# Batched issue of the indirect table gathers on the GpSimd queue, with completion waits between batches

A Trainium2 kernel in raw Bass, reviewed for correctness before it was run.

## The reference

~~~python
import numpy as np
import jax
import jax.numpy as jnp
def _softmax(x, axis=-1):
    return jax.nn.softmax(x, axis=axis)
def _gelu(x):
    return jax.nn.gelu(x, approximate=True)
def _silu(x):
    return jax.nn.silu(x)
def _sigmoid(x):
    return jax.nn.sigmoid(x)
def _layernorm(x, axis=-1, eps=1e-05):
    m = jnp.mean(x, axis=axis, keepdims=True)
    v = jnp.var(x, axis=axis, keepdims=True)
    return (x - m) / jnp.sqrt(v + eps)
def _scatter_add(tgt, idx, src, axis=0):
    return tgt.at[idx].add(src)
def _segment_sum(src, seg, n):
    return jax.ops.segment_sum(src, seg, n)
kernel_name = 'mk_dlrm_tower_d1_rec_r8_107fd1'
def setup_inputs(seed: int=0):
    np.random.seed(seed)
    _w = jnp.asarray
    def _rec_inputs():
        import jax
        import jax.numpy as jnp
        _tk = jax.random.key(seed)
        dense_ctx = jax.random.normal(jax.random.fold_in(_tk, 190), (2048, 16), jnp.float32)
        ids = jnp.stack([jax.random.randint(jax.random.fold_in(_tk, 200 + f), (2048,), 0, v, jnp.int32) for f, v in enumerate([125000, 1250, 1000, 1000, 1000, 1000, 1250, 1250, 1250, 1000, 1000, 1250, 1000, 125000, 12500, 1250, 1250, 12500, 125000, 1000, 1250, 1000, 12500, 12500, 1250, 1250, 1000, 1250, 1250, 1250, 1250, 1250, 12500, 1250, 1000, 1250, 1000, 12500, 12500])], axis=1)
        tbl_0 = 0.05 * jax.random.normal(jax.random.fold_in(_tk, 500 + 0), (125000, 64), jnp.float32)
        tbl_1 = 0.05 * jax.random.normal(jax.random.fold_in(_tk, 500 + 1), (1250, 64), jnp.float32)
        tbl_2 = 0.05 * jax.random.normal(jax.random.fold_in(_tk, 500 + 2), (1000, 64), jnp.float32)
        tbl_3 = 0.05 * jax.random.normal(jax.random.fold_in(_tk, 500 + 3), (1000, 64), jnp.float32)
        tbl_4 = 0.05 * jax.random.normal(jax.random.fold_in(_tk, 500 + 4), (1000, 64), jnp.float32)
        tbl_5 = 0.05 * jax.random.normal(jax.random.fold_in(_tk, 500 + 5), (1000, 64), jnp.float32)
        tbl_6 = 0.05 * jax.random.normal(jax.random.fold_in(_tk, 500 + 6), (1250, 64), jnp.float32)
        tbl_7 = 0.05 * jax.random.normal(jax.random.fold_in(_tk, 500 + 7), (1250, 64), jnp.float32)
        tbl_8 = 0.05 * jax.random.normal(jax.random.fold_in(_tk, 500 + 8), (1250, 64), jnp.float32)
        tbl_9 = 0.05 * jax.random.normal(jax.random.fold_in(_tk, 500 + 9), (1000, 64), jnp.float32)
        tbl_10 = 0.05 * jax.random.normal(jax.random.fold_in(_tk, 500 + 10), (1000, 64), jnp.float32)
        tbl_11 = 0.05 * jax.random.normal(jax.random.fold_in(_tk, 500 + 11), (1250, 64), jnp.float32)
        tbl_12 = 0.05 * jax.random.normal(jax.random.fold_in(_tk, 500 + 12), (1000, 64), jnp.float32)
        tbl_13 = 0.05 * jax.random.normal(jax.random.fold_in(_tk, 500 + 13), (125000, 64), jnp.float32)
        tbl_14 = 0.05 * jax.random.normal(jax.random.fold_in(_tk, 500 + 14), (12500, 64), jnp.float32)
        tbl_15 = 0.05 * jax.random.normal(jax.random.fold_in(_tk, 500 + 15), (1250, 64), jnp.float32)
        tbl_16 = 0.05 * jax.random.normal(jax.random.fold_in(_tk, 500 + 16), (1250, 64), jnp.float32)
        tbl_17 = 0.05 * jax.random.normal(jax.random.fold_in(_tk, 500 + 17), (12500, 64), jnp.float32)
        tbl_18 = 0.05 * jax.random.normal(jax.random.fold_in(_tk, 500 + 18), (125000, 64), jnp.float32)
        tbl_19 = 0.05 * jax.random.normal(jax.random.fold_in(_tk, 500 + 19), (1000, 64), jnp.float32)
        tbl_20 = 0.05 * jax.random.normal(jax.random.fold_in(_tk, 500 + 20), (1250, 64), jnp.float32)
        tbl_21 = 0.05 * jax.random.normal(jax.random.fold_in(_tk, 500 + 21), (1000, 64), jnp.float32)
        tbl_22 = 0.05 * jax.random.normal(jax.random.fold_in(_tk, 500 + 22), (12500, 64), jnp.float32)
        tbl_23 = 0.05 * jax.random.normal(jax.random.fold_in(_tk, 500 + 23), (12500, 64), jnp.float32)
        tbl_24 = 0.05 * jax.random.normal(jax.random.fold_in(_tk, 500 + 24), (1250, 64), jnp.float32)
        tbl_25 = 0.05 * jax.random.normal(jax.random.fold_in(_tk, 500 + 25), (1250, 64), jnp.float32)
        tbl_26 = 0.05 * jax.random.normal(jax.random.fold_in(_tk, 500 + 26), (1000, 64), jnp.float32)
        tbl_27 = 0.05 * jax.random.normal(jax.random.fold_in(_tk, 500 + 27), (1250, 64), jnp.float32)
        tbl_28 = 0.05 * jax.random.normal(jax.random.fold_in(_tk, 500 + 28), (1250, 64), jnp.float32)
        tbl_29 = 0.05 * jax.random.normal(jax.random.fold_in(_tk, 500 + 29), (1250, 64), jnp.float32)
        tbl_30 = 0.05 * jax.random.normal(jax.random.fold_in(_tk, 500 + 30), (1250, 64), jnp.float32)
        tbl_31 = 0.05 * jax.random.normal(jax.random.fold_in(_tk, 500 + 31), (1250, 64), jnp.float32)
        tbl_32 = 0.05 * jax.random.normal(jax.random.fold_in(_tk, 500 + 32), (12500, 64), jnp.float32)
        tbl_33 = 0.05 * jax.random.normal(jax.random.fold_in(_tk, 500 + 33), (1250, 64), jnp.float32)
        tbl_34 = 0.05 * jax.random.normal(jax.random.fold_in(_tk, 500 + 34), (1000, 64), jnp.float32)
        tbl_35 = 0.05 * jax.random.normal(jax.random.fold_in(_tk, 500 + 35), (1250, 64), jnp.float32)
        tbl_36 = 0.05 * jax.random.normal(jax.random.fold_in(_tk, 500 + 36), (1000, 64), jnp.float32)
        tbl_37 = 0.05 * jax.random.normal(jax.random.fold_in(_tk, 500 + 37), (12500, 64), jnp.float32)
        tbl_38 = 0.05 * jax.random.normal(jax.random.fold_in(_tk, 500 + 38), (12500, 64), jnp.float32)
        _rk = jax.random.fold_in(_tk, 7)
        W_top1 = 0.0833333 * jax.random.normal(jax.random.fold_in(_tk, 801), (144, 512), jnp.float32)
        W_top2 = 0.0441942 * jax.random.normal(jax.random.fold_in(_tk, 802), (512, 256), jnp.float32)
        W_top3 = 0.0625 * jax.random.normal(jax.random.fold_in(_tk, 803), (256, 1), jnp.float32)
        b_top1 = jnp.zeros((512,), jnp.float32)
        b_top2 = jnp.zeros((256,), jnp.float32)
        return (dense_ctx, ids, tbl_0, tbl_1, tbl_2, tbl_3, tbl_4, tbl_5, tbl_6, tbl_7, tbl_8, tbl_9, tbl_10, tbl_11, tbl_12, tbl_13, tbl_14, tbl_15, tbl_16, tbl_17, tbl_18, tbl_19, tbl_20, tbl_21, tbl_22, tbl_23, tbl_24, tbl_25, tbl_26, tbl_27, tbl_28, tbl_29, tbl_30, tbl_31, tbl_32, tbl_33, tbl_34, tbl_35, tbl_36, tbl_37, tbl_38, W_top1, b_top1, W_top2, b_top2, W_top3)
    dense_ctx, ids, tbl_0, tbl_1, tbl_2, tbl_3, tbl_4, tbl_5, tbl_6, tbl_7, tbl_8, tbl_9, tbl_10, tbl_11, tbl_12, tbl_13, tbl_14, tbl_15, tbl_16, tbl_17, tbl_18, tbl_19, tbl_20, tbl_21, tbl_22, tbl_23, tbl_24, tbl_25, tbl_26, tbl_27, tbl_28, tbl_29, tbl_30, tbl_31, tbl_32, tbl_33, tbl_34, tbl_35, tbl_36, tbl_37, tbl_38, W_top1, b_top1, W_top2, b_top2, W_top3 = _rec_inputs()
    def _L0_rec_setup():
        import jax, jax.numpy as jnp
        import numpy as np
        B, F, E, UNITS = (1024, 39, 64, 128)
        key = jax.random.key(seed)
        k1, k2 = jax.random.split(key)
        embeds = jax.random.normal(k1, (B, F, E), dtype=jnp.float32)
        inner_w = jax.random.normal(k2, (UNITS, F), dtype=jnp.float32) * (2.0 / (UNITS + F)) ** 0.5
        return {'embeds': embeds, 'inner_w': inner_w}
    _L0_rec_all = _L0_rec_setup()
    _L0_rec_in = {k: v for k, v in _L0_rec_all.items() if k in ('inner_w',)}
    del _L0_rec_all
    return {'dense_ctx': dense_ctx, 'ids': ids, 'tbl_0': tbl_0, 'tbl_1': tbl_1, 'tbl_2': tbl_2, 'tbl_3': tbl_3, 'tbl_4': tbl_4, 'tbl_5': tbl_5, 'tbl_6': tbl_6, 'tbl_7': tbl_7, 'tbl_8': tbl_8, 'tbl_9': tbl_9, 'tbl_10': tbl_10, 'tbl_11': tbl_11, 'tbl_12': tbl_12, 'tbl_13': tbl_13, 'tbl_14': tbl_14, 'tbl_15': tbl_15, 'tbl_16': tbl_16, 'tbl_17': tbl_17, 'tbl_18': tbl_18, 'tbl_19': tbl_19, 'tbl_20': tbl_20, 'tbl_21': tbl_21, 'tbl_22': tbl_22, 'tbl_23': tbl_23, 'tbl_24': tbl_24, 'tbl_25': tbl_25, 'tbl_26': tbl_26, 'tbl_27': tbl_27, 'tbl_28': tbl_28, 'tbl_29': tbl_29, 'tbl_30': tbl_30, 'tbl_31': tbl_31, 'tbl_32': tbl_32, 'tbl_33': tbl_33, 'tbl_34': tbl_34, 'tbl_35': tbl_35, 'tbl_36': tbl_36, 'tbl_37': tbl_37, 'tbl_38': tbl_38, 'W_top1': W_top1, 'b_top1': b_top1, 'W_top2': W_top2, 'b_top2': b_top2, 'W_top3': W_top3, 'L0_rec_inner_w': _L0_rec_in['inner_w']}
def reference(dense_ctx, ids, tbl_0, tbl_1, tbl_2, tbl_3, tbl_4, tbl_5, tbl_6, tbl_7, tbl_8, tbl_9, tbl_10, tbl_11, tbl_12, tbl_13, tbl_14, tbl_15, tbl_16, tbl_17, tbl_18, tbl_19, tbl_20, tbl_21, tbl_22, tbl_23, tbl_24, tbl_25, tbl_26, tbl_27, tbl_28, tbl_29, tbl_30, tbl_31, tbl_32, tbl_33, tbl_34, tbl_35, tbl_36, tbl_37, tbl_38, W_top1, b_top1, W_top2, b_top2, W_top3, L0_rec_inner_w):
    import jax
    import jax.numpy as jnp
    def _L0_rec_ref(embeds, inner_w):
        import jax, jax.numpy as jnp
        import numpy as np
        B, F, E, UNITS = (1024, 39, 64, 128)
        delta = jnp.einsum('uf,bfe->bue', inner_w, embeds)
        lp = jnp.sum(delta * delta, axis=-1)
        return lp
    e = jnp.stack([tbl_0[ids[:, 0]], tbl_1[ids[:, 1]], tbl_2[ids[:, 2]], tbl_3[ids[:, 3]], tbl_4[ids[:, 4]], tbl_5[ids[:, 5]], tbl_6[ids[:, 6]], tbl_7[ids[:, 7]], tbl_8[ids[:, 8]], tbl_9[ids[:, 9]], tbl_10[ids[:, 10]], tbl_11[ids[:, 11]], tbl_12[ids[:, 12]], tbl_13[ids[:, 13]], tbl_14[ids[:, 14]], tbl_15[ids[:, 15]], tbl_16[ids[:, 16]], tbl_17[ids[:, 17]], tbl_18[ids[:, 18]], tbl_19[ids[:, 19]], tbl_20[ids[:, 20]], tbl_21[ids[:, 21]], tbl_22[ids[:, 22]], tbl_23[ids[:, 23]], tbl_24[ids[:, 24]], tbl_25[ids[:, 25]], tbl_26[ids[:, 26]], tbl_27[ids[:, 27]], tbl_28[ids[:, 28]], tbl_29[ids[:, 29]], tbl_30[ids[:, 30]], tbl_31[ids[:, 31]], tbl_32[ids[:, 32]], tbl_33[ids[:, 33]], tbl_34[ids[:, 34]], tbl_35[ids[:, 35]], tbl_36[ids[:, 36]], tbl_37[ids[:, 37]], tbl_38[ids[:, 38]]], axis=1)
    z = _L0_rec_ref(e, L0_rec_inner_w)
    z = z.reshape(z.shape[0], -1)
    h = jnp.concatenate([z, dense_ctx], axis=1)
    h = jnp.maximum(h @ W_top1 + b_top1, 0.0)
    h = jnp.maximum(h @ W_top2 + b_top2, 0.0)
    y = h @ W_top3
    return y
_drawn_inputs = setup_inputs
def setup_inputs(seed=0):
    import zlib
    import numpy as np
    out = dict(_drawn_inputs(seed))
    spreads = {'b_top1': (0.0, 0.344), 'b_top2': (0.0, 0.1)}
    factors = {'tbl_0': 7.667,
     'tbl_1': 6.316,
     'tbl_2': 7.191,
     'tbl_3': 8.0,
     'tbl_4': 6.245,
     'tbl_5': 7.473,
     'tbl_6': 6.799,
     'tbl_7': 6.71,
     'tbl_8': 6.822,
     'tbl_9': 7.213,
     'tbl_10': 6.627,
     'tbl_11': 7.554,
     'tbl_12': 7.503,
     'tbl_13': 8.0,
     'tbl_14': 7.05,
     'tbl_15': 6.046,
     'tbl_16': 6.225,
     'tbl_17': 7.23,
     'tbl_18': 6.545,
     'tbl_19': 8.0,
     'tbl_20': 6.564,
     'tbl_21': 7.459,
     'tbl_22': 6.405,
     'tbl_23': 6.855,
     'tbl_24': 6.506,
     'tbl_25': 7.432,
     'tbl_26': 6.481,
     'tbl_27': 5.987,
     'tbl_28': 7.94,
     'tbl_29': 6.66,
     'tbl_30': 8.0,
     'tbl_31': 6.829,
     'tbl_32': 7.129,
     'tbl_33': 6.942,
     'tbl_34': 6.631,
     'tbl_35': 7.569,
     'tbl_36': 6.833,
     'tbl_37': 7.87,
     'tbl_38': 7.973}
    for name, (base, spread) in spreads.items():
        noise = np.random.default_rng([zlib.crc32(name.encode()), seed]).standard_normal(out[name].shape)
        drawn = base * np.exp(spread * noise) if base else spread * noise
        out[name] = jnp.asarray(drawn.astype(out[name].dtype))
    for name, factor in factors.items():
        out[name] = (out[name] * factor).astype(out[name].dtype)
    return out
~~~

## The kernel before

This version passed the check below.

~~~python
from contextlib import ExitStack
import concourse.bass as bass
import numpy as np
from concourse import mybir
F32 = mybir.dt.float32
BF16 = mybir.dt.bfloat16
F16 = mybir.dt.float16
F32R = mybir.dt.float32r
I32 = mybir.dt.int32
ALU = mybir.AluOpType
ACT = mybir.ActivationFunctionType
AX = mybir.AxisListType
P = 128
B, F, E, U = 2048, 39, 64, 128
D, H1, H2 = 16, 512, 256
TB = 128
NB = 2 * TB
STEPS = B // NB
KP = 125
WIDE = (slice(0, 112), slice(112, KP))
PAIR_CH = [8] * 6 + [10] * 3
PAIRS = len(PAIR_CH)
N_ONEHOT = 2 * PAIRS
PARTS = 3
GROUPS = [(0, 1), (2, 3), (4, 5), (6, 7), (8,)]
NG = len(GROUPS)
GROUP_OF = {k: g for g, pairs in enumerate(GROUPS) for k in pairs}
IDS_PARTS = (slice(0, 12), slice(12, N_ONEHOT))
IDS_LAST_GROUP = (2, NG - 1)
GATHERS = F - N_ONEHOT
J = 3
EG = 22
PITCH = J * EG
KT = J * F
UG = 4
UNITS = 6
WIDTH = [min(UG, EG - UG * u) for u in range(UNITS)]
ROWS_J = [J] * (UNITS - 1) + [2]
QUADS = 16
XS = 3
STACKED_BY = [3 * 16] * UNITS
STACKED_IN = [sum(STACKED_BY[k::XS]) for k in range(XS)]
SQUARES = QUADS // 2
SUMS = QUADS // 4
L = 2 * QUADS
START = -6.5
JOBS = [("look", (n // 2, n % 2), -3.9 + 1.5 * n) for n in range(2 * PAIRS)]
JOBS += [("mlp", part, at) for part, at in enumerate((22.3, 23, 23.8, 24.6))]
assert len(JOBS) % 2 == 0
UNIT_AT = [QUADS * h + 3 * u for h in range(2) for u in range(UNITS)]
TURN_AT = [at - 6 for at in UNIT_AT]
HIGH_LAG = 0.3
STACK_HIGH_LAG = 0.5
STACK_TOP_LAG = 0.9
LOW_LAG = 0.5
STACK_LOW_LAG = 0.8
JOB_LAG = 0.4
FILL_LAG = 0.6
READ_LAG = -0.2
HOT_AT = [(-9.5, -8.5), (-0.5, 0.7), (4, 5), (9.5, 10.5), (15.5, 16.5)]
IDS_AT = (6, 17.5)
LOOKS = 2 * PAIRS
MLP_READS = [2, 4, 6, 7]
MLPS = MLP_READS[-1]
def mlp_jobs(s):
    for n, (kind, part, at) in enumerate(JOBS):
        if kind == "mlp":
            yield n, at - 20 if isinstance(s, int) and s == STEPS - 1 else at
def timetable(rows, s):
    steps = [(at + k * L, k, name, n) for k in (-1, 0, 1) for at, name, n in rows(s + k)
             if START <= at + k * L < START + L]
    return [step[1:] for step in sorted(steps, key=lambda step: step[0])]
def build(nc, tables, ids, ids_by_field, ids16, dense_t, w_t, w1, b1, w2, b2, w3, out):
    with ExitStack() as ctx:
        def sb(name, shape, dt):
            return ctx.enter_context(nc.sbuf_tensor(name, shape, dt))
        def pb(name, shape, dt):
            return ctx.enter_context(nc.psum_tensor(name, shape, dt))
        def sem(name):
            return ctx.enter_context(nc.semaphore(name))
        x_all = sb("x_all", [P, 4, F * PITCH], F32)
        x = [x_all[:, k, :] for k in range(4)]
        x_slots = [t.rearrange("p (f c) -> p f c", c=PITCH) for t in x]
        sq_all = sb("sq_all", [P, 2, TB * 16], F32)
        sq = [sq_all[:, k, :].rearrange("p (b e) -> p b e", e=16) for k in range(2)]
        in_x = x_all[0:KP, 2:4, :].rearrange("p k c -> p (k c)")
        in_sq = sq_all[0:KP, :, :].rearrange("p k c -> p (k c)")
        STAGE = 2 * 10 * E
        homes = [in_x[:, k * STAGE:] for k in range(4)] + [in_sq[:, k * STAGE:] for k in range(3)]
        home_of = [0, 1, 2, 3, 4, 5, 6, 4, 5]
        stage = [homes[home_of[k]][:, 0:2 * ch * E].rearrange("p (q c e) -> p q c e", q=2, c=ch)
                 for k, ch in enumerate(PAIR_CH)]
        idx = [sb(f"idx{k}", [P, F], I32) for k in range(4)]
        idh = sb("idh", [KP, N_ONEHOT, NB], F16)
        onehot = [sb("onehot0", [KP, 8 * 4 * NB], BF16), sb("onehot1", [KP, 10 * 4 * NB], BF16)]
        hot_of = [onehot[g % 2][:, 0:PAIR_CH[pairs[0]] * 2 * len(pairs) * NB]
                  .rearrange("p (c q b) -> p c q b", c=PAIR_CH[pairs[0]], b=NB) for g, pairs in enumerate(GROUPS)]
        table = [sb(f"table{k}", [KP, 2, ch, PARTS, E], BF16) for k, ch in enumerate(PAIR_CH)]
        row_no = {ch: sb(f"row_no{ch}", [KP, ch], F32) for ch in sorted(set(PAIR_CH))}
        xh = [sb(f"xh{k}", [KT, TB * UG], F32R) for k in range(2)]
        xl = [sb(f"xl{k}", [KT, TB * UG], F32R) for k in range(2)]
        xs = [sb(f"xs{k}", [KT, J, TB * UG], F32R) for k in range(XS)]
        ws_f = sb("ws_f", [KT, U], F32)
        ws = sb("ws", [KT, U], F32R)
        ident = sb("ident", [P, P], F32)
        ones = sb("ones", [P, P], F32)
        zp = sb("zp", [P, TB, SUMS], F32)
        z = [sb(f"z{k}", [P, NB], F32) for k in range(2)]
        dense_f = sb("dense_f", [P, NB], F32)
        dense = sb("dense", [P, NB], F32R)
        y = sb("y", [1, NB], F32)
        w1z = sb("w1z", [P, H1], F32)
        w1d = sb("w1d", [P, H1], F32R)
        w2s = sb("w2s", [P, H1 // P, H2], F32)
        w3s = sb("w3s", [P, H2 // P], F32)
        b1s = sb("b1s", [P, H1 // P], F32)
        b2s = sb("b2s", [P, H2 // P], F32)
        h1 = sb("h1", [P, H1 // P, NB], F32)
        w1d_f = h1[:, 0:2, :].rearrange("p k c -> p (k c)")
        h2 = sb("h2", [P, H2 // P, NB], F32)
        ids_f = onehot[1][0:N_ONEHOT, 0:2 * B].bitcast(I32)
        ids_h = h1[0:N_ONEHOT, :, :].rearrange("p k c -> p (k c)").bitcast(F16)
        delta = [pb(f"delta{k}", [P, 2, TB, UG], F32) for k in range(2)]
        turned = [pb(f"turned{k}", [P, TB * UG], F32) for k in range(2)]
        side = [pb(f"side{k}", [P, 512], F32) for k in range(2)]
        idx_in = [sem(f"idx_in{k}") for k in range(4)]
        gathered = [sem(f"gathered{k}") for k in range(4)]
        ids_raw_in = sem("ids_raw_in")
        ids_half = sem("ids_half")
        ids16_out = sem("ids16_out")
        ids_in = [sem(f"ids_in{part}") for part in range(2)]
        tables_in = [sem(f"tables_in{k}") for k in range(PAIRS)]
        ws_in = sem("ws_in")
        w1d_in = sem("w1d_in")
        dense_in = sem("dense_in")
        rest_in = sem("rest_in")
        bias_in = sem("bias_in")
        stored = sem("stored")
        pads_zero = sem("pads_zero")
        ones_set = sem("ones_set")
        dense_zero = sem("dense_zero")
        w1d_zero = sem("w1d_zero")
        ident_set = sem("ident_set")
        rows_set = sem("rows_set")
        part1 = sem("part1")
        rest1 = sem("rest1")
        part2 = sem("part2")
        split = sem("split")
        hot = sem("hot")
        looked = sem("looked")
        filled = sem("filled")
        turned_up = sem("turned_up")
        xh_ready = sem("xh_ready")
        xl_ready = sem("xl_ready")
        stacked = [sem(f"stacked{k}") for k in range(XS)]
        dense_high = sem("dense_high")
        dense_low = sem("dense_low")
        w_high = sem("w_high")
        w_low = sem("w_low")
        projected = sem("projected")
        squared = sem("squared")
        summed = sem("summed")
        z_ready = sem("z_ready")
        mlp_done = sem("mlp_done")
        mlp_read = sem("mlp_read")
        out_row = out.rearrange("b o -> o b")
        at_units = lambda s: s * 2 * UNITS
        at_quads = lambda s: s * 2 * QUADS
        at_looks = lambda s: (s + 1) * LOOKS
        at_groups = lambda s: (s + 1) * NG
        at_mlps = lambda s: (s - 1) * 4
        at_reads = lambda s: (s - 1) * MLPS
        def in_range(s, first=0, last=STEPS - 1):
            return not isinstance(s, int) or first <= s <= last
        def wait(eng, semaphore, value):
            if not isinstance(value, int) or value > 0:
                eng.wait_ge(semaphore, value)
        def wait_stacked(eng, s, h, u):
            if u < 0:
                u += UNITS
                h -= 1
            if isinstance(s, int) and 2 * s + h < 0:
                return
            eng.wait_ge(stacked[u % XS], (s * 2 + h) * STACKED_IN[u % XS] + sum(STACKED_BY[u % XS:u + 1:XS]))
        def wait_projected(eng, s, h, u):
            if u < 0:
                u += UNITS
                h -= 1
            if isinstance(s, int) and 2 * s + h < 0:
                return
            eng.wait_ge(projected, at_quads(s) + QUADS * h + min(3 * u + 3, QUADS))
        def supersteps(eng, step, first, last):
            assert (last - first) % 2 == 1
            with eng.Fori(0, (last - first + 1) // 2) as i:
                for k in range(2):
                    step(i * 2 + (first + k), (first + k) % 2)
        with nc.Block() as block:
            @block.sync
            def _(sp):
                def load_idx(s, k):
                    sp.dma_start(idx[k][:, :], ids[bass.ds((s * 2 + k % 2) * TB, TB), :]).then_inc(idx_in[k], 16)
                def load_ids(s, part):
                    fields = IDS_PARTS[part]
                    src = ids16[bass.ds(s, 1), fields, :].rearrange("s f b -> (s f b)")
                    for rows in WIDE:
                        sp.dma_start(idh[rows, fields, :].rearrange("p f b -> p (f b)"),
                                     src.partition_broadcast(rows.stop - rows.start)).then_inc(ids_in[part], 16)
                def load_dense(s):
                    for i in range(4):
                        sp.dma_start(dense_f[32 * i:32 * i + D, :], dense_t[:, bass.ds((s - 1) * NB, NB)]).then_inc(dense_in, 16)
                def stack_high(s, h, u):
                    sp.wait_ge(xh_ready, at_units(s) + UNITS * h + u + 1)
                    sp.nop(nofuse=True)
                    wait_projected(sp, s, h, u - XS)
                    w = TB * WIDTH[u]
                    sp.dma_start(xs[u % XS][F:2 * F, :, 0:w].bitcast(F32),
                                 xh[u % 2][:, 0:w].bitcast(F32)).then_inc(stacked[u % XS], 16)
                def stack_low(s, h, u):
                    sp.wait_ge(xl_ready, at_units(s) + UNITS * h + u + 1)
                    w = TB * WIDTH[u]
                    sp.dma_start(xs[u % XS][2 * F:3 * F, :, 0:w].bitcast(F32),
                                 xl[u % 2][:, 0:w].bitcast(F32)).then_inc(stacked[u % XS], 16)
                load_idx(0, 0)
                load_idx(0, 1)
                for k, ch in enumerate(PAIR_CH):
                    if k >= 7:
                        sp.wait_ge(split, k - 3 + 1)
                    for q in range(2):
                        for rows in WIDE:
                            sp.dma_start(stage[k][rows, q, :, :], tables[2 * k + q].rearrange("(p c) e -> p c e", c=ch)[rows, :, :]).then_inc(tables_in[k], 16)
                    if k == 3:
                        for i in range(3):
                            sp.dma_start(ws_f[F * i:F * i + F, :], w_t).then_inc(ws_in, 16)
                load_idx(1, 2)
                load_idx(1, 3)
                sp.wait_ge(hot, 3)
                load_ids(1, 0)
                sp.wait_ge(w1d_zero, 1)
                for i in range(4):
                    sp.dma_start(w1d_f[32 * i:32 * i + D, :], w1[P:P + D, :]).then_inc(w1d_in, 16)
                sp.wait_ge(hot, NG)
                load_ids(1, 1)
                sp.dma_start(w1z[:, :], w1[0:P, :]).then_inc(rest_in, 16)
                sp.dma_start(w2s[:, :, :], w2.rearrange("(k p) n -> p k n", p=P)).then_inc(rest_in, 16)
                with nc.allow_non_contiguous_dma(reason="small vectors, once"):
                    sp.dma_start(w3s[:, :], w3.rearrange("(k p) o -> p (k o)", p=P)).then_inc(rest_in, 16)
                    sp.dma_start(b1s[:, :], b1.rearrange("(k p) -> p k", p=P)).then_inc(bias_in, 16)
                    sp.dma_start(b2s[:, :], b2.rearrange("(k p) -> p k", p=P)).then_inc(bias_in, 16)
                def rows(s):
                    todo = []
                    if in_range(s):
                        todo += [(at + STACK_HIGH_LAG, "stack high", U) for U, at in enumerate(TURN_AT)]
                        todo += [(at + STACK_LOW_LAG, "stack low", U) for U, at in enumerate(TURN_AT)]
                    if in_range(s, last=STEPS - 3):
                        todo += [(QUADS * h - 5, "idx", h) for h in range(2)]
                        todo += [(IDS_AT[part], "ids", part) for part in range(2)]
                    if in_range(s, first=1, last=STEPS):
                        todo += [(-6.4, "dense", 0)]
                    return todo
                def step(s, p):
                    for k, name, n in timetable(rows, s):
                        if name == "stack high":
                            stack_high(s + k, n // UNITS, n % UNITS)
                        elif name == "stack low":
                            stack_low(s + k, n // UNITS, n % UNITS)
                        elif name == "idx":
                            slot = 2 * ((p + k) % 2) + n
                            sp.wait_ge(gathered[slot], (s + k - (p + k) % 2 + 2) * (8 * GATHERS))
                            sp.nop(nofuse=True)
                            load_idx(s + k + 2, slot)
                        elif name == "ids":
                            sp.wait_ge(hot, at_groups(s + k) + IDS_LAST_GROUP[n] + 1)
                            sp.nop(nofuse=True)
                            load_ids(s + k + 2, n)
                        else:
                            wait(sp, dense_low, s + k - 1)
                            sp.nop(nofuse=True)
                            load_dense(s + k)
                sp.wait_ge(dense_zero, 1)
                step(0, 0)
                step(1, 1)
                supersteps(sp, step, 2, STEPS - 3)
                step(STEPS - 2, 0)
                step(STEPS - 1, 1)
                step(STEPS, 0)
                sp.wait_ge(stored, 16 * STEPS)
            @block.gpsimd
            def _(pool):
                def gather(s, p, first=False):
                    for h in range(2):
                        k = 2 * p + h
                        if not first:
                            pool.wait_ge(turned_up, at_units(s - 2) + UNITS * (h + 1))
                        pool.wait_ge(idx_in[k], 16 if first else s * 8 + (16 - 8 * p))
                        if not first:
                            pool.nop(nofuse=True)
                        for f in range(N_ONEHOT, F):
                            pool.indirect_dma_start(
                                x_slots[k][:, f, 0:E], None, tables[f],
                                bass.IndirectOffsetOnAxis(idx[k][:, f:f + 1], 0),
                            ).then_inc(gathered[k], 16)
                for ch, rows in row_no.items():
                    pool.iota(rows[:, :], [[1, ch]], base=0, channel_multiplier=ch,
                              allow_small_or_imprecise_dtypes=True).then_inc(rows_set, 1)
                pool.wait_ge(ones_set, 1)
                pool.affine_select(ident[:, :], ones[:, :], [[-1, P]], ALU.is_equal, 0.0,
                                   base=0, channel_multiplier=1).then_inc(ident_set, 1)
                gather(0, 0, first=True)
                pool.wait_ge(split, 4)
                pool.wait_ge(ids16_out, 16)
                gather(1, 1, first=True)
                supersteps(pool, gather, 2, STEPS - 1)
            @block.tensor
            def _(pe):
                def free_bank(s, n):
                    known = isinstance(s, int)
                    for back in range(3):
                        for m in reversed(range(n if back == 0 else len(JOBS))):
                            kind, what = JOBS[m][:2]
                            there = not known or (s - back >= 1 if kind == "mlp" else -1 <= s - back < STEPS - 1)
                            if m % 2 == n % 2 and there:
                                if kind == "look":
                                    pe.wait_ge(filled, at_looks(s - back) + 2 * what[0] + what[1] + 1)
                                else:
                                    pe.wait_ge(mlp_read, at_reads(s - back) + MLP_READS[what])
                                return
                def look_up(s, n, k, h):
                    free_bank(s, n)
                    g = GROUP_OF[k]
                    if h == 0:
                        pe.wait_ge(hot, at_groups(s) + g + 1)
                    if isinstance(s, int) and s == -1 and h == 0:
                        pe.wait_ge(split, k + 1)
                    for q in range(2):
                        for c in range(PAIR_CH[k]):
                            mm = pe.matmul(side[n % 2][:, q * PARTS * E:(q + 1) * PARTS * E],
                                           hot_of[g][:, c, 2 * (k - GROUPS[g][0]) + q, h * TB:(h + 1) * TB],
                                           table[k][:, q, c, :, :].rearrange("p r e -> p (r e)"),
                                           start=c == 0, stop=c == PAIR_CH[k] - 1)
                    mm.then_inc(looked, 1)
                def mlp(s, n, part, p):
                    if part == 0:
                        pe.wait_ge(z_ready, 2 * s)
                        pe.wait_ge(dense_low, s)
                    free_bank(s, n)
                    bank = side[n % 2]
                    if part < 2:
                        for m in range(2):
                            cols = slice((2 * part + m) * P, (2 * part + m + 1) * P)
                            o = bank[:, m * NB:(m + 1) * NB]
                            pe.matmul(o, w1z[:, cols], z[1 - p][:, :], start=True, stop=False)
                            mm = pe.matmul(o, w1d[:, cols], dense[:, :], start=False, stop=True)
                    elif part == 2:
                        for m in range(2):
                            for k in range(H1 // P):
                                if m == 0:
                                    pe.wait_ge(mlp_read, at_reads(s) + k + 1)
                                mm = pe.matmul(bank[:, m * NB:(m + 1) * NB], w2s[:, k, m * P:(m + 1) * P],
                                               h1[:, k, :], start=k == 0, stop=k == H1 // P - 1)
                    else:
                        for k in range(H2 // P):
                            pe.wait_ge(mlp_read, at_reads(s) + MLP_READS[1] + k + 1)
                            mm = pe.matmul(bank[0:1, 0:NB], w3s[:, k:k + 1], h2[:, k, :],
                                           start=k == 0, stop=k == H2 // P - 1)
                    mm.then_inc(mlp_done, 1)
                def transpose(s, h, u, p):
                    k = 2 * p + h
                    if u == 0:
                        pe.wait_ge(gathered[k], (s - p + 2) * (8 * GATHERS))
                        pe.wait_ge(filled, at_looks(s) + h - 1)
                    wait(pe, xl_ready, at_units(s) + UNITS * h + u - 1)
                    o = turned[u % 2][0:KT, 0:TB * WIDTH[u]].rearrange("p (b g) -> p b g", g=WIDTH[u])
                    for g in range(WIDTH[u]):
                        e0 = UG * u + g
                        mm = pe.transpose(o[:, :, g], x[k][:, e0:e0 + EG * (KT - 1) + 1:EG], ident[:, :])
                    mm.then_inc(turned_up, 1)
                def project(s, h, n):
                    u = min(n // 3, UNITS - 1)
                    if n % 3 == 0:
                        wait_stacked(pe, s, h, u)
                    if n % 2 == 0:
                        wait(pe, squared, (s * 2 + h) * SQUARES + n // 2 - 1)
                    o = delta[n // 2 % 2][:, n % 2, :, :]
                    if n < QUADS - 1:
                        mm = pe.matmul(o.rearrange("p b g -> p (b g)"), ws[:, :], xs[u % XS][:, n % 3, :], start=True, stop=True)
                    else:
                        for j in range(2):
                            mm = pe.matmul(o[:, :, 2 * j:2 * j + 2], ws[:, :],
                                           xs[u % XS][:, j, 0:2 * TB].rearrange("p (b g) -> p b g", g=2), start=True, stop=True)
                    mm.then_inc(projected, 1)
                def rows(s):
                    todo = []
                    if in_range(s):
                        todo += [(at, "transpose", U) for U, at in enumerate(TURN_AT)]
                        todo += [(n, "project", n) for n in range(2 * QUADS)]
                    if in_range(s, last=STEPS - 2):
                        todo += [(at + JOB_LAG, "look up", n) for n, (kind, _, at) in enumerate(JOBS) if kind == "look"]
                    if in_range(s, first=1, last=STEPS):
                        todo += [(at + JOB_LAG, "mlp", n) for n, at in mlp_jobs(s)]
                    return todo
                def step(s, p):
                    for k, name, n in timetable(rows, s):
                        if name == "transpose":
                            transpose(s + k, n // UNITS, n % UNITS, (p + k) % 2)
                        elif name == "project":
                            project(s + k, n // QUADS, n % QUADS)
                        elif name == "look up":
                            look_up(s + k, n, *JOBS[n][1])
                        else:
                            mlp(s + k, n, JOBS[n][1], (p + k) % 2)
                pe.wait_ge(ident_set, 1)
                for n, (kind, what, _) in enumerate(JOBS):
                    if kind == "look":
                        look_up(-1, n, *what)
                pe.wait_ge(pads_zero, 2)
                pe.wait_ge(w_low, 1)
                step(0, 0)
                pe.wait_ge(pads_zero, 4)
                pe.wait_ge(w_low, 3)
                pe.wait_ge(rest_in, 16 * 3)
                step(1, 1)
                supersteps(pe, step, 2, STEPS - 3)
                step(STEPS - 2, 0)
                step(STEPS - 1, 1)
                step(STEPS, 0)
            @block.scalar
            def _(act):
                def high_half(s, h, u):
                    act.wait_ge(turned_up, at_units(s) + UNITS * h + u + 1)
                    wait_stacked(act, s, h, u - 2)
                    w = TB * WIDTH[u]
                    act.activation(xh[u % 2][:, 0:w], turned[u % 2][0:KT, 0:w], ACT.Copy).then_inc(xh_ready, 1)
                def stack_top(s, h, u):
                    act.wait_ge(xh_ready, at_units(s) + UNITS * h + u + 1)
                    wait_projected(act, s, h, u - XS)
                    w = TB * WIDTH[u]
                    act.dma_start(xs[u % XS][0:F, :, 0:w].bitcast(F32),
                                  xh[u % 2][:, 0:w].bitcast(F32)).then_inc(stacked[u % XS], 16)
                def square(s, h, m):
                    act.wait_ge(projected, at_quads(s) + QUADS * h + 2 * m + 2)
                    if m % 2 == 0:
                        wait(act, summed, (s * 2 + h) * SUMS + m // 2 - 1)
                    to = sq[m // 2 % 2][:, :, 8 * (m % 2):8 * (m % 2) + 8].rearrange("p b (q g) -> p q b g", g=UG)
                    act.activation(to, delta[m % 2][:, :, :, :], ACT.Square).then_inc(squared, 1)
                def read_mlp(s, n, part, p):
                    act.wait_ge(mlp_done, at_mlps(s) + part + 1)
                    bank = side[n % 2]
                    if part < 3:
                        to, bias = ((h1, b1s), (h1, b1s), (h2, b2s))[part]
                        for m in range(2):
                            k = 2 * part + m if part < 2 else m
                            act.activation(to[:, k, :], bank[:, m * NB:(m + 1) * NB], ACT.Relu,
                                           bias=bias[:, k:k + 1]).then_inc(mlp_read, 1)
                    else:
                        wait(act, stored, 16 * (s - 1))
                        act.activation(y[:, :], bank[0:1, 0:NB], ACT.Copy).then_inc(mlp_read, 1)
                        act.wait_ge(mlp_read, at_reads(s) + MLPS)
                        act.dma_start(out_row[:, bass.ds((s - 1) * NB, NB)], y[:, :]).then_inc(stored, 16)
                def split_dense(s):
                    act.wait_ge(dense_in, 64 * s)
                    wait(act, mlp_done, at_mlps(s - 1) + 2)
                    act.activation(dense[:, :], dense_f[:, :], ACT.Copy).then_inc(dense_high, 1)
                def rows(s):
                    todo = []
                    if in_range(s):
                        todo += [(at + HIGH_LAG, "high half", U) for U, at in enumerate(TURN_AT)]
                        todo += [(at + STACK_TOP_LAG, "stack top", U) for U, at in enumerate(TURN_AT)]
                        todo += [(2 * m + 1.3, "square", m) for m in range(2 * SQUARES)]
                    if in_range(s, first=1, last=STEPS):
                        todo += [(at + JOB_LAG + READ_LAG, "read mlp", n) for n, at in mlp_jobs(s)]
                        todo += [(-5.2, "dense", 0)]
                    return todo
                def step(s, p):
                    for k, name, n in timetable(rows, s):
                        if name == "high half":
                            high_half(s + k, n // UNITS, n % UNITS)
                        elif name == "stack top":
                            stack_top(s + k, n // UNITS, n % UNITS)
                        elif name == "square":
                            square(s + k, n // SQUARES, n % SQUARES)
                        elif name == "read mlp":
                            read_mlp(s + k, n, JOBS[n][1], (p + k) % 2)
                        else:
                            split_dense(s + k)
                act.dma_start(ids_f, ids_by_field).then_inc(ids_raw_in, 16)
                act.wait_ge(ids_raw_in, 16)
                act.activation(ids_h, ids_f, ACT.Copy).then_inc(ids_half, 1)
                act.wait_ge(ids_half, 1)
                act.dma_start(ids16.rearrange("s f b -> f s b"), ids_h.rearrange("f (s b) -> f s b", b=NB)).then_inc(ids16_out, 16)
                act.wait_ge(ids16_out, 16)
                for part, fields in enumerate(IDS_PARTS):
                    src = ids16[0:1, fields, :].rearrange("s f b -> (s f b)")
                    for rows_ in WIDE:
                        act.dma_start(idh[rows_, fields, :].rearrange("p f b -> p (f b)"),
                                      src.partition_broadcast(rows_.stop - rows_.start)).then_inc(ids_in[part], 16)
                for k in range(PAIRS + 1):
                    if k < PAIRS:
                        act.wait_ge(tables_in[k], 2 * 16 * len(WIDE))
                        act.activation(table[k][:, :, :, 0, :], stage[k], ACT.Copy).then_inc(part1, 1)
                    if k:
                        act.wait_ge(rest1, k)
                        act.activation(table[k - 1][:, :, :, 1, :], stage[k - 1], ACT.Copy).then_inc(part2, 1)
                    if k == 5:
                        act.wait_ge(ws_in, 48)
                        act.activation(ws[:, :], ws_f[:, :], ACT.Copy).then_inc(w_high, 1)
                act.wait_ge(w1d_in, 64)
                act.activation(w1d[:, :], w1d_f, ACT.Copy).then_inc(w_high, 1)
                step(0, 0)
                act.wait_ge(bias_in, 32)
                step(1, 1)
                supersteps(act, step, 2, STEPS - 3)
                step(STEPS - 2, 0)
                step(STEPS - 1, 1)
                step(STEPS, 0)
            @block.vector
            def _(dve):
                def make_hot(s, g, part):
                    pairs = GROUPS[g]
                    ch = PAIR_CH[pairs[0]]
                    if part == 0:
                        dve.wait_ge(ids_in[g >= 3], (s + 2) * (16 * len(WIDE)))
                        if g >= 2:
                            dve.wait_ge(looked, at_looks(s) + 2 * GROUPS[g - 2][-1] + 2)
                        elif not (isinstance(s, int) and s == -1):
                            dve.wait_ge(looked, at_looks(s - 1) + 2 * GROUPS[4 if g == 0 else 3][-1] + 2)
                    for c in range(part * ch // 2, (part + 1) * ch // 2):
                        ins = dve.tensor_scalar(hot_of[g][:, c, :, :], idh[:, 2 * pairs[0]:2 * pairs[-1] + 2, :],
                                                row_no[ch][:, c:c + 1], None, ALU.is_equal)
                    if part == 1:
                        ins.then_inc(hot, 1)
                def low_half(s, h, u):
                    dve.wait_ge(xh_ready, at_units(s) + UNITS * h + u + 1)
                    w = TB * WIDTH[u]
                    dve.tensor_tensor(xl[u % 2][:, 0:w], turned[u % 2][0:KT, 0:w], xh[u % 2][:, 0:w].bitcast(F32),
                                      ALU.subtract).then_inc(xl_ready, 1)
                def fill(s, n, k, h, p):
                    dve.wait_ge(looked, at_looks(s) + 2 * k + h + 1)
                    parts = side[n % 2][:, 0:2 * PARTS * E].rearrange("p (q r e) -> p q e r", q=2, r=PARTS)
                    dve.tensor_reduce(x_slots[2 * p + h][:, 2 * k:2 * k + 2, 0:E], parts, AX.X, ALU.add).then_inc(filled, 1)
                def add_up(s, h, r, p):
                    dve.wait_ge(squared, (s * 2 + h) * SQUARES + 2 * r + 2)
                    if r == 0:
                        wait(dve, z_ready, 2 * s + h)
                    dve.tensor_reduce(zp[:, :, r], sq[r % 2], AX.X, ALU.add).then_inc(summed, 1)
                    if r == SUMS - 1:
                        dve.wait_ge(summed, (s * 2 + h) * SUMS + SUMS)
                        dve.tensor_reduce(z[p][:, h * TB:(h + 1) * TB], zp[:, :, :], AX.X, ALU.add).then_inc(z_ready, 1)
                def split_dense(s):
                    dve.wait_ge(dense_high, s)
                    dve.tensor_tensor(dense[64:P, :], dense_f[64:P, :], dense[64:P, :].bitcast(F32), ALU.subtract).then_inc(dense_low, 1)
                def rows(s):
                    todo = []
                    if in_range(s):
                        todo += [(at + LOW_LAG, "low half", U) for U, at in enumerate(TURN_AT)]
                        todo += [(4 * r + 3.8, "add up", r) for r in range(2 * SUMS)]
                    if in_range(s, last=STEPS - 2):
                        todo += [(at + FILL_LAG, "fill", n) for n, (kind, _, at) in enumerate(JOBS) if kind == "look"]
                        todo += [(at, "hot", (g, part)) for g in range(1, NG) for part, at in enumerate(HOT_AT[g])]
                    if in_range(s, last=STEPS - 3):
                        todo += [(L + at, "hot first", part) for part, at in enumerate(HOT_AT[0])]
                    if in_range(s, first=1, last=STEPS):
                        todo += [(-4.7, "dense", 0)]
                    return todo
                def step(s, p):
                    for k, name, n in timetable(rows, s):
                        if name == "low half":
                            low_half(s + k, n // UNITS, n % UNITS)
                        elif name == "add up":
                            add_up(s + k, n // SUMS, n % SUMS, (p + k) % 2)
                        elif name == "fill":
                            fill(s + k, n, *JOBS[n][1], (p + k + 1) % 2)
                        elif name == "hot":
                            make_hot(s + k, *n)
                        elif name == "hot first":
                            make_hot(s + k + 1, 0, n)
                        else:
                            split_dense(s + k)
                dve.memset(ones[:, :], 1.0).then_inc(ones_set, 1)
                dve.memset(dense_f[:, :], 0.0).then_inc(dense_zero, 1)
                for t in x_slots[0:2]:
                    dve.memset(t[:, :, E:PITCH], 0.0).then_inc(pads_zero, 1)
                dve.wait_ge(rows_set, len(row_no))
                make_hot(-1, 0, 0)
                make_hot(-1, 0, 1)
                dve.wait_ge(ids16_out, 16)
                dve.memset(w1d_f, 0.0).then_inc(w1d_zero, 1)
                def fill_first(pair):
                    for n, (kind, what, _) in enumerate(JOBS):
                        if kind == "look" and what[0] == pair:
                            fill(-1, n, *what, 0)
                for k in range(PAIRS + 1):
                    if k < PAIRS:
                        dve.wait_ge(part1, k + 1)
                        dve.tensor_tensor(stage[k], stage[k], table[k][:, :, :, 0, :], ALU.subtract).then_inc(rest1, 1)
                    if k:
                        dve.wait_ge(part2, k)
                        dve.tensor_tensor(table[k - 1][:, :, :, 2, :], stage[k - 1], table[k - 1][:, :, :, 1, :],
                                          ALU.subtract).then_inc(split, 1)
                    if k == 6:
                        dve.wait_ge(w_high, 1)
                        dve.tensor_tensor(ws[0:F, :], ws_f[0:F, :], ws[0:F, :].bitcast(F32), ALU.subtract).then_inc(w_low, 1)
                    if k >= 2:
                        fill_first(k - 2)
                    if k in (1, 3, 5, 7):
                        for part in range(2):
                            make_hot(-1, (k + 1) // 2, part)
                fill_first(PAIRS - 1)
                for t in x_slots[2:4]:
                    dve.memset(t[:, :, E:PITCH], 0.0).then_inc(pads_zero, 1)
                make_hot(0, 0, 0)
                make_hot(0, 0, 1)
                dve.wait_ge(w_high, 2)
                for i in (1, 3):
                    dve.tensor_tensor(w1d[32 * i:32 * i + D, :], w1d_f[32 * i:32 * i + D, :],
                                      w1d[32 * i:32 * i + D, :].bitcast(F32), ALU.subtract).then_inc(w_low, 1)
                step(0, 0)
                step(1, 1)
                supersteps(dve, step, 2, STEPS - 3)
                step(STEPS - 2, 0)
                step(STEPS - 1, 1)
                step(STEPS, 0)
def kernel(**inputs):
    import concourse.bacc as bacc
    from concourse.bass_utils import run_bass_kernel_spmd as run
    nc = bacc.Bacc("TRN2", target_bir_lowering=False, num_devices=1, dynamic_dma_scratch_size=8192)
    arrays = {}
    def put(name, a):
        a = np.ascontiguousarray(a)
        arrays[name] = a
        return nc.dram_tensor(name, a.shape, mybir.dt.from_np(a.dtype), kind="ExternalInput").ap()
    small = []
    for ch in PAIR_CH:
        small += [f for f in range(F) if inputs[f"tbl_{f}"].shape[0] == KP * ch and f not in small][:2]
    slots = small + [f for f in range(F) if f not in small]
    ids = np.asarray(inputs["ids"])
    tables = [put(f"tbl_{f}", inputs[f"tbl_{f}"]) for f in slots]
    args = [
        put("ids", ids[:, slots]),
        put("ids_by_field", ids[:, small].T),
        nc.dram_tensor("ids16", (STEPS, N_ONEHOT, NB), F16, kind="Internal").ap(),
        put("dense_t", np.asarray(inputs["dense_ctx"]).T),
        put("w_t", np.asarray(inputs["L0_rec_inner_w"])[:, slots].T),
    ]
    args += [put(n, inputs[n]) for n in ("W_top1", "b_top1", "W_top2", "b_top2", "W_top3")]
    out = nc.dram_tensor("out", (B, 1), F32, kind="ExternalOutput").ap()
    build(nc, tables, *args, out)
    r = run(nc, [arrays], core_ids=[0])
    return r.results[0]["out"]
~~~

## The change

The 21 indirect gathers that fill one half-batch slot of `x` were issued back to back on the GpSimd queue. The change limits how many are outstanding: after every `BATCH = 4` gathers, Pool waits on that slot's own `gathered[k]` semaphore until all gathers issued so far have landed, then issues the next four. The wait value is the slot's running total from earlier supersteps plus 16 per gather issued in this call. The two prologue calls use plain constants, and the loop uses an expression in the superstep number, followed by the same `nop(nofuse=True)` as the other waits.

~~~diff
--- before.py
+++ after.py
@@ -27,8 +27,9 @@
 GROUP_OF = {k: g for g, pairs in enumerate(GROUPS) for k in pairs}
 IDS_PARTS = (slice(0, 12), slice(12, N_ONEHOT))
 IDS_LAST_GROUP = (2, NG - 1)
 GATHERS = F - N_ONEHOT
+BATCH = 4
 J = 3
 EG = 22
 PITCH = J * EG
 KT = J * F
@@ -294,8 +295,13 @@
                         pool.wait_ge(idx_in[k], 16 if first else s * 8 + (16 - 8 * p))
                         if not first:
                             pool.nop(nofuse=True)
                         for f in range(N_ONEHOT, F):
+                            done = 16 * (f - N_ONEHOT)
+                            if done and (f - N_ONEHOT) % BATCH == 0:
+                                pool.wait_ge(gathered[k], done if first else (s - p) * (8 * GATHERS) + done)
+                                if not first:
+                                    pool.nop(nofuse=True)
                             pool.indirect_dma_start(
                                 x_slots[k][:, f, 0:E], None, tables[f],
                                 bass.IndirectOffsetOnAxis(idx[k][:, f:f + 1], 0),
                             ).then_inc(gathered[k], 16)
~~~

## The check

The check is the build for the chip, then a run in the instruction-level simulator with its race detector on. The run must end, and the outputs must be finite and agree with the reference within bounds. The ways it can end:

A. it passes
B. a data race: two accesses to the same memory (SBUF, PSUM or DRAM) that nothing orders, a PSUM bank conflict among them
C. a semaphore race: a wait that different increments can meet, or an increment or clear that is not ordered with a wait and can change what the wait sees
D. deadlock or hang: instructions wait on each other for ever, whether the build finds the cycle, the simulator stops, or the run times out
E. NaN or inf turns up in an output or on the way
F. wrong values: finite, but they differ from the reference by more than the check allows
G. a read of memory that was never written or still holds another tile's data, or an access out of bounds
H. the build refuses the kernel: no space, an operand or instruction that the hardware rules do not allow, or a check of the builder such as low-precision accumulation
I. the chip stops the program with an error

## The review, before the run

Only Pool's `gather` changes. Operands, addresses, dtypes, buffers and increments are the same as before, so the review concerns the new waits.

**Wait values.** `GATHERS = 39 - 18 = 21`, so one call adds 21·16 = 336 to each `gathered[k]`. The test `done and (f - N_ONEHOT) % BATCH == 0` fires at gather numbers 4, 8, 12, 16 and 20, with `done` = 64, 128, 192, 256 and 320. At each point exactly that many increments have been issued in this call. No wait asks for an increment that comes later in Pool's own stream.

**Base in the loop.** Slot `k = 2 * p + h` is filled once per two supersteps. Before superstep s it has been filled (s − p)/2 times, which gives (s − p)·168 = `(s - p) * (8 * GATHERS)`.
- s=2, p=0: base 336, waits 400 to 656, end 672. PE waits for `(s - p + 2) * (8 * GATHERS)` = 672.
- s=3, p=1: base 336, the same.
- s=7, p=1: base 1008, last partial wait 1328, end 1344.

With `STEPS = 8`, `supersteps(pool, gather, 2, STEPS - 1)` makes three trips. `(first + k) % 2` gives p=0 for even s and p=1 for odd s.

**Prologue.** `gather(0, 0, first=True)` and `gather(1, 1, first=True)` use `done` alone. Slots 0, 1 and slots 2, 3 start at zero, so the base is right.

**Two DMAs on one semaphore.** The Trainium skill's page on DMA warns that a partial count can be met by a later transfer's early engine completions. Here every partial wait equals the total issued so far, so it cannot pass until every earlier gather has landed. The next four are issued only after that. The final 336 now depends on gather 20 alone.

**Other waiters on `gathered`.**
- PE waits for the full count at `u == 0`. The next fill of that slot first waits for `turned_up` at the end of that slot's transposes, which follow PE's wait.
- SP waits for the full count before `load_idx`. The next fill needs the `idx_in[k]` that this load raises.

So no increment of the next round can run ahead of either wait.

**Deadlock.** This is the place that deserves the least trust, since Pool now blocks in the middle of a call. What it waits for is its own indirect DMAs, already issued, whose index load was awaited through `idx_in[k]`. They depend on no other engine's later work. Before `pool.wait_ge(split, 4)`, the table split on ACT and DVE does not wait for Pool's gathers. Pool sets `rows_set` and `ident_set` before the first gather. No cycle appears.

**Memory ordering.**
- Gathers write fields 18 to 38, columns 0 to 63, of `x_slots[k]`.
- `fill` writes fields 0 to 17, and the pad memsets write columns 64 to 65.
- Reuse of `x` is still guarded by `turned_up`, and of the staging area by `split >= 4`.
- `idx[k]` is reloaded only after the full count.

The added waits can only add ordering edges.

**Build.** An expression wait followed by `pool.nop(nofuse=True)` and an indirect DMA already existed in this function. So did a constant wait directly before an indirect DMA. PE already waits on the same form of expression. The extra waits use only five distinct offsets in the loop, so register pressure should be modest.

**Time.** There are 5 waits × 16 slot fills = 80 extra waits. At about 2 µs each by the skill's DMA fixed cost, that is at most about 160 µs, too little for a hang-style timeout. It may cost speed.

**Numerics and uninitialised reads.** The same bytes land in the same places, and PE still waits for all 21 gathers.

Chances: A 95%, B 1%, C 1%, D 1%, E 0%, F 0.5%, G 0.5%, H 1%, I 0%.
Forecast: A

## The result

The version passed the check. It also gave the right result on a Trainium2 chip.

## An earlier try

An earlier version of this change failed with a semaphore race:

~~~text
SemaphoreRace: Pool (I-849) waits for semaphore $104 gathered0 >= 16, which can be met by Pool (I-843) (incremented it to 16) and also by Pool (I-846) (incremented it to 32): on hardware the wait may pass after either.
~~~

From that version to this one:

~~~diff
--- before.py
+++ after.py
@@ -28,7 +28,7 @@
 IDS_PARTS = (slice(0, 12), slice(12, N_ONEHOT))
 IDS_LAST_GROUP = (2, NG - 1)
 GATHERS = F - N_ONEHOT
-IN_FLIGHT = 2
+BATCH = 4
 J = 3
 EG = 22
 PITCH = J * EG
@@ -296,8 +296,8 @@
                         if not first:
                             pool.nop(nofuse=True)
                         for f in range(N_ONEHOT, F):
-                            if f >= N_ONEHOT + IN_FLIGHT:
-                                done = 16 * (f - N_ONEHOT - IN_FLIGHT + 1)
+                            done = 16 * (f - N_ONEHOT)
+                            if done and (f - N_ONEHOT) % BATCH == 0:
                                 pool.wait_ge(gathered[k], done if first else (s - p) * (8 * GATHERS) + done)
                                 if not first:
                                     pool.nop(nofuse=True)
~~~

## Which parts matter

Each of these was run through the same check:

- the change without its part at lines 298 to 298 (from `pool.indirect_dma_start(`) of the kernel before: passed the check

## Why

**Partial waits on `gathered[k]`.** This is the riskiest part, and the earlier try shows why. In both versions each gather adds 16 to the slot's one semaphore.

The earlier try began waiting at `f >= N_ONEHOT + IN_FLIGHT` with `IN_FLIGHT = 2`. Before the third gather of a call, two had been issued, a total of 32. The value waited for was `16 * (20 - 18 - 2 + 1)` = 16.

The tool names just that: `gathered0 >= 16` "can be met by Pool (I-843) (incremented it to 16) and also by Pool (I-846) (incremented it to 32)". Only the prologue call `gather(0, 0, first=True)` waits for 16 on `gathered0`. So I-843 and I-846 are its first two gathers (f = 18 and 19), and the wait stands before the third. A count of 16 did not say which gather had landed.

The Trainium skill's page "DMA: Bandwidth & Descriptors" gives the hardware side. A DMA's 16 increments come from engines that finish independently, so two DMAs in flight on one semaphore can fill a lower count together.

The present version sets `done = 16 * (f - N_ONEHOT)` and waits only where `(f - N_ONEHOT) % BATCH == 0`. At zero-based gather 4 four gathers have been issued and the wait is for 64. At 8, 12, 16 and 20 it is for 128, 192, 256 and 320. Each is the whole total issued so far, so it is met only when every earlier gather is complete. Gathers within a batch can still overlap, because no wait separates them.

**The base in the loop.** One call adds 21·16 = 336. Before superstep s the slot has been filled (s − p)/2 times, and `(s - p) * (8 * GATHERS)` is 168·(s − p). For s = 2, p = 0 that is 336, with waits from 400 to 656. PE's `(s - p + 2) * (8 * GATHERS)` then asks for 672, which the last gather completes.

A base one fill too high, or `done` counted one gather ahead, would make Pool wait for increments that only its own later instructions issue, and it would stop there. That slip was not run.

**Rounds cannot mix.** Pool's loop calls start with `pool.wait_ge(turned_up, at_units(s - 2) + UNITS * (h + 1))`. PE raises that only after its own full-count wait at `u == 0`. SP's full-count wait stands before `load_idx(s + k + 2, slot)`, and that load raises the `idx_in[k]` for which Pool waits. So neither waiter can be passed by a later round's increments.

**No cycle.** A partial wait needs only gathers that stand earlier in Pool's own code, already issued, with their index tile awaited. Before the first gather Pool has already issued the instructions that raise `rows_set` and `ident_set`.

**The data.** Addresses, sources and final counts are unchanged. With the wait block left out the kernel also passed. The new waits are therefore not what makes the result right; they only had to avoid adding a race or a hang.

**Not settled.** Nothing printed shows whether the batches make the kernel faster or slower. Other values of `BATCH`, and a lagging window with one semaphore for each gather in flight, were not run.

## On a chip

This version also gave the right result on a Trainium2 chip, so correctness there has been seen, though how many runs that covers is not stated. What remains open is the cost of the added Pool waits, for which no timing is shown.

## The review in hindsight

The review was right. The deciding step was "Here every partial wait equals the total issued so far, so it cannot pass until every earlier gather has landed." That equality is exactly what the earlier try lacked: it waited for 16 with 32 issued, and the tool refused it.

The review also checked the base with numbers (336, 400 to 656, 672). It then followed PE's and SP's full-count waits into the next round, which closed the other way for an increment to reach the wrong wait. The deadlock step rested on Pool waiting only for its own earlier gathers, and the run bears it out.

The time estimate of at most about 160 µs was arithmetic from the skill's fixed cost, and no run shown tests it.

## What to carry to other kernels

When several DMAs in flight share one semaphore, a wait for less than the total issued so far can be met by different completions; the simulator reported such a wait here as a semaphore race. To throttle such a stream, one way, which passed here, is to issue a batch and wait for the full running total before the next one; the skill's remedy is one semaphore per slot in flight. When a partial wait is added to a loop, work out base, partial values and final count for a first and a later trip, and check that no earlier wait can be met by the next round's increments; here every earlier waiter has passed before they begin.
